# First full version: gated LoRA MLP with residual and adapter-selected token mix, hand-synchronised in raw engine blocks with split-precision matmuls and streamed weights

A Trainium2 kernel in raw Bass, reviewed for correctness before it was run.

## The reference

~~~python
import numpy as np
import jax
import jax.numpy as jnp
def _softmax(x, axis=-1):
    return jax.nn.softmax(x, axis=axis)
def _gelu(x):
    return jax.nn.gelu(x, approximate=True)
def _silu(x):
    return jax.nn.silu(x)
def _sigmoid(x):
    return jax.nn.sigmoid(x)
def _layernorm(x, axis=-1, eps=1e-05):
    m = jnp.mean(x, axis=axis, keepdims=True)
    v = jnp.var(x, axis=axis, keepdims=True)
    return (x - m) / jnp.sqrt(v + eps)
def _scatter_add(tgt, idx, src, axis=0):
    return tgt.at[idx].add(src)
def _segment_sum(src, seg, n):
    return jax.ops.segment_sum(src, seg, n)
kernel_name = 'mk_cond_resid_d2_seqx_r4_ab3681'
def setup_inputs(seed: int=0):
    np.random.seed(seed)
    _w = jnp.asarray
    def _rec_inputs():
        import jax
        import jax.numpy as jnp
        _rk = jax.random.key(seed)
        x = -0.0003929 + 0.9999 * jax.random.normal(jax.random.fold_in(_rk, 1), (64, 64, 512), jnp.float32)
        _lenS = 64 - jax.random.randint(jax.random.fold_in(_rk, 7), (64,), 0, max(1, 64 // 4) + 1, jnp.int32)
        _lenS2 = 64 - jax.random.randint(jax.random.fold_in(_rk, 8), (64,), 0, max(1, 64 // 4) + 1, jnp.int32)
        itok_B_0_7 = jax.random.randint(jax.random.fold_in(_rk, 11), (64,), 0, 8, jnp.int32)
        return (x, itok_B_0_7)
    x, itok_B_0_7 = _rec_inputs()
    def _L0_cond_setup():
        import jax, jax.numpy as jnp
        import numpy as np
        def _lora_linear(x, W, A, B, adapter_indices):
            base = jnp.einsum('bsd,df->bsf', x, W)
            Ai = A[adapter_indices]
            Bi = B[adapter_indices]
            lora = jnp.einsum('bsr,brf->bsf', jnp.einsum('bsd,bdr->bsr', x, Ai), Bi)
            return base + lora
        key = jax.random.key(seed)
        ks = jax.random.split(key, 10)
        H, I, N, R = (512, 2048, 8, 16)
        B, S = (4, 512)
        std_h = 1.0 / np.sqrt(H)
        std_i = 1.0 / np.sqrt(I)
        x = jax.random.normal(ks[0], (B, S, H), dtype=jnp.float32)
        adapter_indices = jax.random.randint(ks[1], (B,), 0, N, dtype=jnp.int32)
        Wg = jax.random.normal(ks[2], (H, I), dtype=jnp.float32) * std_h
        Wu = jax.random.normal(ks[3], (H, I), dtype=jnp.float32) * std_h
        Wd = jax.random.normal(ks[4], (I, H), dtype=jnp.float32) * std_i
        Ag = jax.random.normal(ks[5], (N, H, R), dtype=jnp.float32) * std_h
        Bg = jnp.zeros((N, R, I), dtype=jnp.float32) + 0.01
        Au = jax.random.normal(ks[6], (N, H, R), dtype=jnp.float32) * std_h
        Bu = jnp.zeros((N, R, I), dtype=jnp.float32) + 0.01
        Ad = jax.random.normal(ks[7], (N, I, R), dtype=jnp.float32) * std_i
        Bd = jnp.zeros((N, R, H), dtype=jnp.float32) + 0.01
        return {'x': x, 'Wg': Wg, 'Wu': Wu, 'Wd': Wd, 'Ag': Ag, 'Bg': Bg, 'Au': Au, 'Bu': Bu, 'Ad': Ad, 'Bd': Bd, 'adapter_indices': adapter_indices}
    _L0_cond_all = _L0_cond_setup()
    _L0_cond_in = {k: v for k, v in _L0_cond_all.items() if k in ('Wg', 'Wu', 'Wd', 'Ag', 'Bg', 'Au', 'Bu', 'Ad', 'Bd')}
    del _L0_cond_all
    def _L1_cond_setup():
        import jax, jax.numpy as jnp
        import numpy as np
        B, C, D, T, N_SUBJECTS = (128, 64, 64, 512, 8)
        key = jax.random.key(seed)
        kx, ks, kw = jax.random.split(key, 3)
        x = jax.random.normal(kx, (B, C, T), dtype=jnp.float32)
        subjects = jax.random.randint(ks, (B,), 0, N_SUBJECTS, dtype=jnp.int64)
        weights = jax.random.normal(kw, (N_SUBJECTS, C, D), dtype=jnp.float32) * (1.0 / C ** 0.5)
        return {'x': x, 'subjects': subjects, 'weights': weights}
    _L1_cond_all = _L1_cond_setup()
    _L1_cond_in = {k: v for k, v in _L1_cond_all.items() if k in ('weights',)}
    del _L1_cond_all
    return {'x': x, 'itok_B_0_7': itok_B_0_7, 'L0_cond_Wg': _L0_cond_in['Wg'], 'L0_cond_Wu': _L0_cond_in['Wu'], 'L0_cond_Wd': _L0_cond_in['Wd'], 'L0_cond_Ag': _L0_cond_in['Ag'], 'L0_cond_Bg': _L0_cond_in['Bg'], 'L0_cond_Au': _L0_cond_in['Au'], 'L0_cond_Bu': _L0_cond_in['Bu'], 'L0_cond_Ad': _L0_cond_in['Ad'], 'L0_cond_Bd': _L0_cond_in['Bd'], 'L1_cond_weights': _L1_cond_in['weights']}
def reference(x, itok_B_0_7, L0_cond_Wg, L0_cond_Wu, L0_cond_Wd, L0_cond_Ag, L0_cond_Bg, L0_cond_Au, L0_cond_Bu, L0_cond_Ad, L0_cond_Bd, L1_cond_weights):
    import jax
    import jax.numpy as jnp
    def _L0_cond_ref(x, Wg, Wu, Wd, Ag, Bg, Au, Bu, Ad, Bd, adapter_indices):
        import jax, jax.numpy as jnp
        import numpy as np
        def _lora_linear(x, W, A, B, adapter_indices):
            base = jnp.einsum('bsd,df->bsf', x, W)
            Ai = A[adapter_indices]
            Bi = B[adapter_indices]
            lora = jnp.einsum('bsr,brf->bsf', jnp.einsum('bsd,bdr->bsr', x, Ai), Bi)
            return base + lora
        gate = _lora_linear(x, Wg, Ag, Bg, adapter_indices)
        up = _lora_linear(x, Wu, Au, Bu, adapter_indices)
        h = jax.nn.silu(gate) * up
        return _lora_linear(h, Wd, Ad, Bd, adapter_indices)
    def _L1_cond_ref(x, subjects, weights):
        import jax, jax.numpy as jnp
        import numpy as np
        B, C, D, T, N_SUBJECTS = (128, 64, 64, 512, 8)
        w = weights[subjects]
        out = jnp.einsum('bct,bcd->bdt', x, w)
        return out
    x = x + _L0_cond_ref(x, L0_cond_Wg, L0_cond_Wu, L0_cond_Wd, L0_cond_Ag, L0_cond_Bg, L0_cond_Au, L0_cond_Bu, L0_cond_Ad, L0_cond_Bd, itok_B_0_7)
    x = x + _L1_cond_ref(x, itok_B_0_7, L1_cond_weights)
    return x
_drawn_inputs = setup_inputs
def setup_inputs(seed=0):
    import zlib
    import numpy as np
    out = dict(_drawn_inputs(seed))
    spreads = {'L0_cond_Bg': (0.009999999776482582, 0.2),
     'L0_cond_Bu': (0.009999999776482582, 0.2),
     'L0_cond_Bd': (0.009999999776482582, 0.2)}
    factors = {}
    for name, (base, spread) in spreads.items():
        noise = np.random.default_rng([zlib.crc32(name.encode()), seed]).standard_normal(out[name].shape)
        drawn = base * np.exp(spread * noise) if base else spread * noise
        out[name] = jnp.asarray(drawn.astype(out[name].dtype))
    for name, factor in factors.items():
        out[name] = (out[name] * factor).astype(out[name].dtype)
    return out
~~~

## The kernel

A first version; none has passed the check yet.

The kernel computes both residual layers for 8 groups of 512 tokens. It streams 16 packed weight chunks per group through two slots and splits the fp32 operands of the MLP and LoRA matmuls into float32r high and low parts, so that three fast matmuls stand in for one fp32 matmul; the token mix stays a plain fp32 matmul. LoRA is done for all adapters at once, with an `is_equal` mask keeping the right 16 of 128 rank rows. The loop is software-pipelined: each chunk prepares the next chunk's weights, and the first four chunks of a group finish the previous group (LoRA down, residual, mix, store) and project the next group's LoRA input.

~~~python
from contextlib import ExitStack
import concourse.bass as bass
from concourse import mybir
F32 = mybir.dt.float32
F32R = mybir.dt.float32r
I32 = mybir.dt.int32
ALU = mybir.AluOpType
ACT = mybir.ActivationFunctionType
P = 128
BATCH, SEQ, D, I = 64, 64, 512, 2048
ADAPTERS, RANK = 8, 16
TOK = 512
GROUPS = BATCH * SEQ // TOK
TILES = TOK // P
PER = TOK // SEQ
KT = D // P
CHUNKS = I // P
HEAD = 4
GW = (KT + 1) * P
DW = D + P
PACK = 2 * GW + DW
def cond_resid_kernel(nc, x, xt, idx, packed, a_gu, b_d, w1, row_adapter, out):
    ctx = ExitStack()
    with ctx:
        def sb(name, shape, dt=F32):
            return ctx.enter_context(nc.sbuf_tensor(name, shape, dt))
        def sem(name):
            return ctx.enter_context(nc.semaphore(name))
        raw = [sb(f"raw{i}", [P, PACK]) for i in range(2)]
        w_hi = [sb(f"w_hi{i}", [P, PACK], F32R) for i in range(2)]
        w_lo = [sb(f"w_lo{i}", [P, PACK], F32R) for i in range(2)]
        xt_raw = sb("xt_raw", [P, KT * TOK])
        xt_hi = [sb(f"xt_hi{i}", [P, KT * TOK], F32R) for i in range(2)]
        xt_lo = [sb(f"xt_lo{i}", [P, KT * TOK], F32R) for i in range(2)]
        a_raw = sb("a_raw", [P, KT * 2 * P])
        a_hi = sb("a_hi", [P, KT * 2 * P], F32R)
        a_lo = sb("a_lo", [P, KT * 2 * P], F32R)
        bd_raw = sb("bd_raw", [P, D])
        bd_hi = sb("bd_hi", [P, D], F32R)
        bd_lo = sb("bd_lo", [P, D], F32R)
        t_f = sb("t_f", [P, TOK])
        t_hi = [[sb(f"t_hi{u}{i}", [P, TOK], F32R) for i in range(2)] for u in range(2)]
        t_lo = [[sb(f"t_lo{u}{i}", [P, TOK], F32R) for i in range(2)] for u in range(2)]
        td_f = sb("td_f", [P, TOK])
        td_hi = sb("td_hi", [P, TOK], F32R)
        td_lo = sb("td_lo", [P, TOK], F32R)
        act_g = sb("act_g", [P, TOK])
        h_f = sb("h_f", [P, TOK])
        h_hi = [sb(f"h_hi{i}", [P, TOK], F32R) for i in range(2)]
        h_lo = [sb(f"h_lo{i}", [P, TOK], F32R) for i in range(2)]
        x1 = sb("x1", [P, TILES, D])
        y = sb("y", [P, TILES, D])
        mix = sb("mix", [P, TILES, P])
        idx_i = sb("idx_i", [P, BATCH], I32)
        idx_f = sb("idx_f", [P, BATCH])
        row_ad = sb("row_ad", [P, 1])
        mask = sb("mask", [P, BATCH])
        gate_ps = ctx.enter_context(nc.psum_tensor("gate_ps", [P, TOK], F32))
        up_ps = ctx.enter_context(nc.psum_tensor("up_ps", [P, TOK], F32))
        td_ps = ctx.enter_context(nc.psum_tensor("td_ps", [P, TOK], F32))
        misc_ps = ctx.enter_context(nc.psum_tensor("misc_ps", [P, TOK], F32))
        out_ps = [ctx.enter_context(nc.psum_tensor(f"out_ps{j}", [P, D], F32)) for j in range(TILES)]
        const_in = sem("const_in")
        raw_in = [sem(f"raw_in{i}") for i in range(2)]
        xt_in = sem("xt_in")
        x_in = sem("x_in")
        mix_in = sem("mix_in")
        y_out = [sem(f"y_out{j}") for j in range(TILES)]
        hi_done = {n: sem(f"hi_{n}") for n in "gud"}
        lo_done = {n: sem(f"lo_{n}") for n in "gud"}
        const_hi = sem("const_hi")
        const_lo = sem("const_lo")
        mask_done = sem("mask_done")
        mix_zero = sem("mix_zero")
        xt_hi_done = sem("xt_hi_done")
        xt_lo_done = sem("xt_lo_done")
        gate_done = sem("gate_done")
        up_done = sem("up_done")
        down_done = sem("down_done")
        silu_done = sem("silu_done")
        h_done = sem("h_done")
        h_hi_done = sem("h_hi_done")
        h_lo_done = sem("h_lo_done")
        t_done = sem("t_done")
        t_masked = sem("t_masked")
        t_hi_done = sem("t_hi_done")
        t_lo_done = sem("t_lo_done")
        td_done = sem("td_done")
        td_masked = sem("td_masked")
        td_hi_done = sem("td_hi_done")
        td_lo_done = sem("td_lo_done")
        out_done = sem("out_done")
        x1_done = sem("x1_done")
        mixed = sem("mixed")
        y_done = sem("y_done")
        COLS = {"g": (0, GW), "u": (GW, 2 * GW), "d": (2 * GW, PACK)}
        def run_groups(eng, chunk, first, last):
            def head(g, par, fin, prep):
                for c in range(HEAD):
                    chunk(g, par, c, c % 2, fin, prep)
            def rest(g, par):
                with eng.Fori(0, (CHUNKS - HEAD) // 2) as p:
                    for k in range(2):
                        chunk(g, par, p * 2 + (HEAD + k), k, False, False)
            first()
            head(0, 0, False, True)
            with eng.Fori(0, GROUPS // 2 - 1) as it:
                rest(it * 2, 0)
                head(it * 2 + 1, 1, True, True)
                rest(it * 2 + 1, 1)
                head(it * 2 + 2, 0, True, True)
            rest(GROUPS - 2, 0)
            head(GROUPS - 1, 1, True, False)
            rest(GROUPS - 1, 1)
            last()
        block = ctx.enter_context(nc.Block())
        @block.sync
        def _(sp):
            for s in range(2):
                sp.dma_start(raw[s][:, :], packed[s]).then_inc(raw_in[s], 16)
            with sp.Fori(0, GROUPS * CHUNKS // 2 - 1) as p:
                c = sp.snap(((p + 1) * 2) % CHUNKS)
                for k in range(2):
                    sp.wait_ge(lo_done["d"], p * 2 + k + 1)
                    sp.dma_start(raw[k][:, :], packed[bass.ds(c + k, 1)].rearrange("a p n -> (a p) n"))\
                      .then_inc(raw_in[k], 16)
        @block.gpsimd
        def _(pool):
            pool.memset(mix[:, :, :], 0.0).then_inc(mix_zero, 1)
            pool.dma_start(xt_raw[:, :], xt[0]).then_inc(xt_in, 16)
            pool.wait_ge(const_in, 16 * 5)
            pool.wait_ge(mix_zero, 1)
            def load(g, first):
                if not first:
                    pool.wait_ge(y_done, g * TILES)
                src = x[0] if first else x[bass.ds(g, 1)].rearrange("a p j d -> (a p) j d")
                pool.dma_start(x1[:, :, :], src).then_inc(x_in, 16)
                for b in range(PER):
                    q = SEQ * (b % 2)
                    n = pool.value_load(idx_i[0:1, b:b + 1] if first else idx_i[0:1, bass.ds(g * PER + b, 1)],
                                        min_val=0, max_val=ADAPTERS - 1)
                    pool.dma_start(mix[q:q + SEQ, b // 2, q:q + SEQ],
                                   w1[bass.ds(n, 1)].rearrange("a c d -> (a c) d")).then_inc(mix_in, 16)
            def load_next_xt(g, at):
                pool.wait_ge(xt_lo_done, g)
                pool.wait_ge(xt_hi_done, g)
                pool.dma_start(xt_raw[:, :], at).then_inc(xt_in, 16)
            def store(g):
                for j in range(TILES):
                    pool.wait_ge(y_done, g * TILES + (j + 1))
                    dst = out[g] if isinstance(g, int) else out[bass.ds(g, 1)].rearrange("a p j d -> (a p) j d")
                    pool.dma_start(dst[:, j, :], y[:, j, :]).then_inc(y_out[j], 16)
            load(0, True)
            load_next_xt(1, xt[1])
            with pool.Fori(1, GROUPS - 1) as g:
                store(g - 1)
                load(g, False)
                load_next_xt(g + 1, xt[bass.ds(g + 1, 1)].rearrange("a p n -> (a p) n"))
            store(GROUPS - 2)
            load(GROUPS - 1, False)
            store(GROUPS - 1)
            for j in range(TILES):
                pool.wait_ge(y_out[j], 16 * GROUPS)
        @block.scalar
        def _(act):
            act.dma_start(a_raw[:, :], a_gu).then_inc(const_in, 16)
            act.dma_start(bd_raw[:, :], b_d).then_inc(const_in, 16)
            act.dma_start(row_ad[:, :], row_adapter).then_inc(const_in, 16)
            act.dma_start(idx_i[0:SEQ, :], idx.partition_broadcast(SEQ)).then_inc(const_in, 16)
            act.dma_start(idx_i[SEQ:P, :], idx.partition_broadcast(SEQ)).then_inc(const_in, 16)
            def weights_hi(n, s, slot, first=False):
                a, b = COLS[n]
                if n == "g" or first:
                    act.wait_ge(raw_in[slot], 16 * (slot + 1) if first else (s + 2 - slot) * 8)
                if not first:
                    act.wait_ge({"g": gate_done, "u": up_done, "d": down_done}[n], s - 1)
                act.activation(w_hi[slot][:, a:b], raw[slot][:, a:b], ACT.Copy).then_inc(hi_done[n], 1)
            def split_xt(g, par):
                act.wait_ge(xt_in, g * 16 + 16)
                act.activation(xt_hi[par][:, :], xt_raw[:, :], ACT.Copy).then_inc(xt_hi_done, 1)
            def t_part(g, par, u):
                act.wait_ge(t_masked, g * 2 + (u + 1))
                act.activation(t_hi[u][par][:, :], t_f[:, :], ACT.Copy).then_inc(t_hi_done, 1)
            def chunk(g, par, c, cpar, fin, prep):
                s = g * CHUNKS + c
                nxt = (cpar + 1) % 2
                first = isinstance(c, int) and isinstance(g, int) and g == 0 and c == 0
                if first:
                    for n in "gud":
                        weights_hi_1(n)
                else:
                    weights_hi("g", s + 1, nxt)
                if prep and isinstance(c, int) and c == 3:
                    t_part(g + 1, 1 - par, 0)
                act.wait_ge(gate_done, s + 1)
                if not first:
                    act.wait_ge(h_done, s)
                act.activation(act_g[:, :], gate_ps[:, :], ACT.Silu).then_inc(silu_done, 1)
                if fin and isinstance(c, int) and c == 0:
                    act.wait_ge(td_masked, g)
                    act.activation(td_hi[:, :], td_f[:, :], ACT.Copy).then_inc(td_hi_done, 1)
                if not first:
                    weights_hi("u", s + 1, nxt)
                    weights_hi("d", s + 1, nxt)
                if prep and isinstance(c, int) and c == 2:
                    split_xt(g + 1, 1 - par)
                if prep and isinstance(c, int) and c == 3:
                    t_part(g + 1, 1 - par, 1)
                act.wait_ge(h_done, s + 1)
                act.activation(h_hi[cpar][:, :], h_f[:, :], ACT.Copy).then_inc(h_hi_done, 1)
            def weights_hi_1(n):
                a, b = COLS[n]
                act.wait_ge(raw_in[1], 16)
                act.activation(w_hi[1][:, a:b], raw[1][:, a:b], ACT.Copy).then_inc(hi_done[n], 1)
            def first():
                act.wait_ge(const_in, 16 * 5)
                act.activation(a_hi[:, :], a_raw[:, :], ACT.Copy).then_inc(const_hi, 1)
                act.activation(bd_hi[:, :], bd_raw[:, :], ACT.Copy).then_inc(const_hi, 1)
                split_xt(0, 0)
                for n in "gud":
                    a, b = COLS[n]
                    act.wait_ge(raw_in[0], 16)
                    act.activation(w_hi[0][:, a:b], raw[0][:, a:b], ACT.Copy).then_inc(hi_done[n], 1)
                t_part(0, 0, 0)
                t_part(0, 0, 1)
            def last():
                act.wait_ge(td_masked, GROUPS)
                act.activation(td_hi[:, :], td_f[:, :], ACT.Copy).then_inc(td_hi_done, 1)
            run_groups(act, chunk, first, last)
        @block.vector
        def _(dve):
            def lo(dst, src, hi):
                return dve.tensor_tensor(dst, src, hi.bitcast(F32), ALU.subtract)
            def weights_lo(n, s, slot):
                a, b = COLS[n]
                dve.wait_ge(hi_done[n], s + 1)
                lo(w_lo[slot][:, a:b], raw[slot][:, a:b], w_hi[slot][:, a:b]).then_inc(lo_done[n], 1)
            def split_xt(g, par):
                dve.wait_ge(xt_hi_done, g + 1)
                lo(xt_lo[par][:, :], xt_raw[:, :], xt_hi[par][:, :]).then_inc(xt_lo_done, 1)
            def masked(dst, src, g):
                m = mask[:, g * PER:(g + 1) * PER] if isinstance(g, int) else mask[:, bass.ds(g * PER, PER)]
                return dve.tensor_tensor(dst[:, :].rearrange("p (b t) -> p b t", t=SEQ),
                                         src[:, :].rearrange("p (b t) -> p b t", t=SEQ),
                                         m.unsqueeze(2).to_broadcast([P, PER, SEQ]), ALU.mult)
            def t_mask(g, par, u, first=False):
                dve.wait_ge(t_done, g * 2 + (u + 1))
                if not (first and u == 0):
                    dve.wait_ge(t_hi_done, g * 2 + u)
                masked(t_f, misc_ps, g).then_inc(t_masked, 1)
            def t_part(g, par, u):
                dve.wait_ge(t_hi_done, g * 2 + (u + 1))
                lo(t_lo[u][par][:, :], t_f[:, :], t_hi[u][par][:, :]).then_inc(t_lo_done, 1)
            def td_mask(g):
                dve.wait_ge(td_done, g + 1)
                masked(td_f, td_ps, g).then_inc(td_masked, 1)
            def td_part(g):
                dve.wait_ge(td_hi_done, g + 1)
                lo(td_lo[:, :], td_f[:, :], td_hi[:, :]).then_inc(td_lo_done, 1)
            def make_x1(g, j):
                if j == 0:
                    dve.wait_ge(x_in, g * 16 + 16)
                dve.wait_ge(out_done, g * TILES + (j + 1))
                dve.tensor_tensor(x1[:, j, :], out_ps[j][:, :], x1[:, j, :], ALU.add).then_inc(x1_done, 1)
            def make_y(g, j):
                dve.wait_ge(mixed, g * TILES + (j + 1))
                if not (isinstance(g, int) and g == 0):
                    dve.wait_ge(y_out[j], g * 16)
                dve.tensor_tensor(y[:, j, :], misc_ps[:, :], x1[:, j, :], ALU.add).then_inc(y_done, 1)
            def first():
                dve.wait_ge(const_in, 16 * 5)
                dve.tensor_copy(idx_f[:, :], idx_i[:, :]).then_inc(mask_done, 1)
                dve.wait_ge(mask_done, 1)
                dve.tensor_scalar(mask[:, :], idx_f[:, :], row_ad[:, 0:1], None, ALU.is_equal)\
                   .then_inc(mask_done, 1)
                dve.wait_ge(const_hi, 1)
                lo(a_lo[:, :], a_raw[:, :], a_hi[:, :]).then_inc(const_lo, 1)
                dve.wait_ge(const_hi, 2)
                lo(bd_lo[:, :], bd_raw[:, :], bd_hi[:, :]).then_inc(const_lo, 1)
                split_xt(0, 0)
                for n in "gud":
                    weights_lo(n, 0, 0)
                dve.wait_ge(mask_done, 2)
                for u in range(2):
                    t_mask(0, 0, u, True)
                    t_part(0, 0, u)
            def chunk(g, par, c, cpar, fin, prep):
                s = g * CHUNKS + c
                nxt = (cpar + 1) % 2
                at = c if isinstance(c, int) else -1
                weights_lo("g", s + 1, nxt)
                if fin and at == 0:
                    td_mask(g - 1)
                if fin and at == 1:
                    make_y(g - 1, 0)
                if fin and at == 2:
                    make_y(g - 1, 3)
                if prep and at == 3:
                    t_mask(g + 1, 1 - par, 0)
                    t_part(g + 1, 1 - par, 0)
                weights_lo("u", s + 1, nxt)
                if fin and at == 0:
                    td_part(g - 1)
                if fin and at == 1:
                    make_y(g - 1, 1)
                weights_lo("d", s + 1, nxt)
                if prep and at == 2:
                    split_xt(g + 1, 1 - par)
                if prep and at == 3:
                    t_mask(g + 1, 1 - par, 1)
                    t_part(g + 1, 1 - par, 1)
                dve.wait_ge(silu_done, s + 1)
                dve.wait_ge(up_done, s + 1)
                if not (isinstance(g, int) and g == 0 and at == 0):
                    dve.wait_ge(h_hi_done, s)
                dve.tensor_tensor(h_f[:, :], up_ps[:, :], act_g[:, :], ALU.mult).then_inc(h_done, 1)
                dve.wait_ge(h_hi_done, s + 1)
                lo(h_lo[cpar][:, :], h_f[:, :], h_hi[cpar][:, :]).then_inc(h_lo_done, 1)
                if fin and at == 0:
                    for j in range(TILES):
                        make_x1(g - 1, j)
                if fin and at == 1:
                    make_y(g - 1, 2)
            def last():
                td_mask(GROUPS - 1)
                td_part(GROUPS - 1)
                for j in range(TILES):
                    make_x1(GROUPS - 1, j)
                for j in range(TILES):
                    make_y(GROUPS - 1, j)
            run_groups(dve, chunk, first, last)
        @block.tensor
        def _(pe):
            def three(ps, st, mv, start, stop):
                pe.matmul(ps, st[0], mv[0], start=start, stop=False)
                pe.matmul(ps, st[0], mv[1], start=False, stop=False)
                return pe.matmul(ps, st[1], mv[0], start=False, stop=stop)
            def cols(pair, a, b):
                return pair[0][:, a:b], pair[1][:, a:b]
            def project(ps, n, u, slot, par):
                w, xp = (w_hi[slot], w_lo[slot]), (xt_hi[par], xt_lo[par])
                a = COLS[n][0]
                for k in range(KT):
                    three(ps[:, :], cols(w, a + k * P, a + k * P + P), cols(xp, k * TOK, k * TOK + TOK),
                          k == 0, False)
                return three(ps[:, :], cols(w, a + KT * P, a + KT * P + P),
                             (t_hi[u][par][:, :], t_lo[u][par][:, :]), False, True)
            def gate(s, slot, g, par, first=False, lora=False):
                pe.wait_ge(lo_done["g"], s + 1)
                if lora:
                    pe.wait_ge(t_lo_done, g * 2 + 2)
                if not first:
                    pe.wait_ge(silu_done, s)
                project(gate_ps, "g", 0, slot, par).then_inc(gate_done, 1)
            def up(s, slot, par, first=False):
                pe.wait_ge(lo_done["u"], s + 1)
                if not first:
                    pe.wait_ge(h_done, s)
                project(up_ps, "u", 1, slot, par).then_inc(up_done, 1)
            def down(s, slot, start, stop):
                pe.wait_ge(lo_done["d"], s + 1)
                pe.wait_ge(h_lo_done, s + 1)
                w, h = (w_hi[slot], w_lo[slot]), (h_hi[slot], h_lo[slot])
                a = COLS["d"][0]
                m = three(td_ps[:, :], cols(w, a + D, a + D + P), cols(h, 0, TOK), start, stop)
                if stop:
                    m.then_inc(td_done, 1)
                for j in range(TILES):
                    m = three(out_ps[j][:, :], cols(h, j * P, j * P + P), cols(w, a, a + D), start, False)
                m.then_inc(down_done, 1)
            def lora_down(g):
                pe.wait_ge(td_lo_done, g + 1)
                for j in range(TILES):
                    three(out_ps[j][:, :], cols((td_hi, td_lo), j * P, j * P + P), cols((bd_hi, bd_lo), 0, D),
                          False, True).then_inc(out_done, 1)
            def mix_tile(g, j):
                if j == 0:
                    pe.wait_ge(mix_in, (g + 1) * (16 * PER))
                pe.wait_ge(x1_done, g * TILES + (j + 1))
                if j:
                    pe.wait_ge(y_done, g * TILES + j)
                pe.matmul(misc_ps[:, :], mix[:, j, :], x1[:, j, :], start=True, stop=True).then_inc(mixed, 1)
            def lora_a(g, par, u):
                if u == 0:
                    pe.wait_ge(xt_lo_done, g + 1)
                    if not (isinstance(g, int) and g == 0) and not (isinstance(g, int) and g == 1):
                        pe.wait_ge(y_done, (g - 1) * TILES)
                if not (isinstance(g, int) and g == 0 and u == 0):
                    pe.wait_ge(t_masked, g * 2 + u)
                for k in range(KT):
                    a = (k * 2 + u) * P
                    m = three(misc_ps[:, :], cols((a_hi, a_lo), a, a + P),
                              cols((xt_hi[par], xt_lo[par]), k * TOK, k * TOK + TOK), k == 0, k == KT - 1)
                m.then_inc(t_done, 1)
            def first():
                pe.wait_ge(const_lo, 2)
                for u in range(2):
                    lora_a(0, 0, u)
            def chunk(g, par, c, cpar, fin, prep):
                s = g * CHUNKS + c
                at = c if isinstance(c, int) else -1
                begin = isinstance(g, int) and g == 0 and at == 0
                gate(s, cpar, g, par, first=begin, lora=at == 0)
                if fin and at in (1, 2):
                    mix_tile(g - 1, 0 if at == 1 else 3)
                if at == 0:
                    if fin:
                        down(s - 1, 1 - cpar, False, True)
                else:
                    if fin and at == 1:
                        pe.wait_ge(x1_done, g * TILES)
                        pe.wait_ge(td_masked, g)
                    down(s - 1, 1 - cpar, at == 1, False)
                if fin and at == 1:
                    mix_tile(g - 1, 1)
                if prep and at == 3:
                    lora_a(g + 1, 1 - par, 1)
                up(s, cpar, par, first=begin)
                if fin and at == 0:
                    lora_down(g - 1)
                if fin and at == 1:
                    mix_tile(g - 1, 2)
                if prep and at == 2:
                    lora_a(g + 1, 1 - par, 0)
            def last():
                down(GROUPS * CHUNKS - 1, 1, False, True)
                lora_down(GROUPS - 1)
                for j in range(TILES):
                    mix_tile(GROUPS - 1, j)
            run_groups(pe, chunk, first, last)
def kernel(x, itok_B_0_7, L0_cond_Wg, L0_cond_Wu, L0_cond_Wd, L0_cond_Ag, L0_cond_Bg, L0_cond_Au,
           L0_cond_Bu, L0_cond_Ad, L0_cond_Bd, L1_cond_weights):
    import numpy as np
    import concourse.bacc as bacc
    from concourse.bass_utils import run_bass_kernel_spmd
    ar = np.ascontiguousarray
    xf = np.asarray(x).reshape(GROUPS, TOK, D)
    def rows(w):
        return np.asarray(w).reshape(KT, P, CHUNKS, P).transpose(2, 1, 0, 3).reshape(CHUNKS, P, KT * P)
    def lora_b(b):
        return np.asarray(b).reshape(P, CHUNKS, P).transpose(1, 0, 2)
    def lora_a(a, n):
        return np.asarray(a).transpose(1, 0, 2).reshape(n, P, P)
    arrays = {
        "x": ar(xf.reshape(GROUPS, TILES, P, D).transpose(0, 2, 1, 3)),
        "xt": ar(xf.reshape(GROUPS, TOK, KT, P).transpose(0, 3, 2, 1).reshape(GROUPS, P, KT * TOK)),
        "idx": ar(np.asarray(itok_B_0_7)),
        "packed": ar(np.concatenate([
            rows(L0_cond_Wg), lora_b(L0_cond_Bg), rows(L0_cond_Wu), lora_b(L0_cond_Bu),
            np.asarray(L0_cond_Wd).reshape(CHUNKS, P, D), lora_a(L0_cond_Ad, CHUNKS)], axis=2)),
        "a_gu": ar(np.stack([lora_a(L0_cond_Ag, KT), lora_a(L0_cond_Au, KT)], axis=1)
                   .transpose(2, 0, 1, 3).reshape(P, KT * 2 * P)),
        "b_d": ar(np.asarray(L0_cond_Bd).reshape(P, D)),
        "w1": ar(np.asarray(L1_cond_weights)),
        "row_adapter": (np.arange(P) // RANK).astype(np.float32).reshape(P, 1),
    }
    nc = bacc.Bacc("TRN2", target_bir_lowering=False, num_devices=1)
    args = [nc.dram_tensor(n, a.shape, mybir.dt.from_np(a.dtype), kind="ExternalInput").ap()
            for n, a in arrays.items()]
    out = nc.dram_tensor("y_out_dram", (GROUPS, P, TILES, D), F32, kind="ExternalOutput").ap()
    cond_resid_kernel(nc, *args, out)
    r = run_bass_kernel_spmd(nc, [arrays], core_ids=[0])
    y = r.results[0]["y_out_dram"]
    return y.transpose(0, 2, 1, 3).reshape(BATCH, SEQ, D)
~~~

## The check

The check is the build for the chip, then a run in the instruction-level simulator with its race detector on. The run must end, and the outputs must be finite and agree with the reference within bounds. The ways it can end:

A. it passes
B. a data race: two accesses to the same memory (SBUF, PSUM or DRAM) that nothing orders, a PSUM bank conflict among them
C. a semaphore race: a wait that different increments can meet, or an increment or clear that is not ordered with a wait and can change what the wait sees
D. deadlock or hang: instructions wait on each other for ever, whether the build finds the cycle, the simulator stops, or the run times out
E. NaN or inf turns up in an output or on the way
F. wrong values: finite, but they differ from the reference by more than the check allows
G. a read of memory that was never written or still holds another tile's data, or an access out of bounds
H. the build refuses the kernel: no space, an operand or instruction that the hardware rules do not allow, or a check of the builder such as low-precision accumulation
I. the chip stops the program with an error

## The review, before the run

**Weight stream: `raw`, `w_hi`, `w_lo` (least trusted).** SP loads `raw[0]` and `raw[1]` once. It then runs `sp.Fori(0, GROUPS * CHUNKS // 2 - 1)`, which is 63 trips with one load per slot. The Pool loop `Fori(1, GROUPS - 1)`, followed by an explicit `load(GROUPS - 1, False)`, shows that the end bound is exclusive. Each slot therefore gets 64 loads, 128 chunks in all, and `raw_in[0]` and `raw_in[1]` both end at 64·16 = 1024.

Reuse inside the stream is sound. A reload waits on `lo_done["d"]`, which follows all hi and lo reads of that slot. An overwrite of `w_hi` waits on `gate_done`, `up_done` or `down_done` of the chunk two back.

The consumer prefetches one chunk ahead. In `chunk`, ACT runs `weights_hi("g", s + 1, nxt)` on every non-first chunk and waits for `raw_in[slot]` at `(s + 2 - slot) * 8`, with `s` already advanced.
- Chunk 2, slot 0: 32, two loads, correct.
- Chunk 127, slot 1 (asked for while s = 126): 128·8 = 1024, met exactly.
- Chunk 128, slot 0 (asked for while s = 127): 130·8 = 1040, a 65th load that SP never issues.

Nothing guards the last trip. `rest(GROUPS - 1, 1)` uses the same `Fori` body as every other group, and `fin` and `prep` do not gate the weight prefetch.

ACT therefore stops before the last Silu. DVE stops in `weights_lo("g", 128, 0)`, waiting for `hi_done["g"] >= 129`. PE can finish `gate(127)`, `down(126)` and `up(127)`. In `last()` it then waits for `lo_done["d"] >= 128`, which was met in chunk 126, and for `h_lo_done >= 128`, which never comes. Pool waits in its final `store` for `y_done`. No engine can free another.

**Earlier deadlocks.** None found.
- Start-up: `lora_a`, `t_mask`, `t_part` alternate through `t_done`, `t_masked`, `t_hi_done` without a cycle.
- Group heads: at chunk 2, `split_xt(g+1)` needs Pool's xt load. That load sits behind `store(g-1)` and `y_done >= 4g`. `make_y(g-1, 3)` precedes the split on DVE, and `mix_tile(g-1, 3)` needs only `gate` before it on PE.

**PSUM.** Eight one-bank tensors fill eight banks.
- `gate_ps` is protected by `silu_done`, `up_ps` by `h_done`.
- `td_ps` and `out_ps` restart only after `td_masked >= g` and `x1_done >= 4g`.
- `misc_ps` is shared by `lora_a` and `mix_tile`. It is ordered by `t_masked`, `y_done`, and the chunk-0 gate's wait on `t_lo_done`.
- Each accumulation group has its bank to itself, so no start flag clears another group's bits.

**SBUF hand-offs.**
- `h_hi` is rewritten after `down_done >= s`; `h_lo` after `up_done >= s + 1`, which follows `down(s-1)` on PE.
- `act_g` and `h_f` are guarded by `h_done` and `h_hi_done`.
- `xt_raw` is reloaded after both xt semaphores.
- `x1` and `mix` are reloaded after all four `y_done` of the group.
- `y` is rewritten after `y_out[j]`.
- DVE read-after-write pairs (idx to mask, `t_f` to `t_lo`, `x1` to `y`) each have a semaphore path.

**DMA semaphores.** `const_in` is waited at 80 for five loads. `mix_in` is waited at 128 per group for eight loads. The others have one transfer in flight. No partial count can pass a wait.

**Space and initialisation.** SBUF use is about 158 KiB per partition. `mix` is zeroed before its diagonal blocks land, ordered by `mix_zero`.

**Layouts and numerics.** The packing of `rows`, `lora_b`, `lora_a` and `a_gu` matches the column slices. Mask row p is adapter p // 16. `mix[c, d]` as stationary gives the required `bct,bcd->bdt`. Dropping the lo·lo product is harmless. No DVE instruction takes two PSUM inputs.

**Residual doubts.** A builder rule on float32r operands or on register expressions in waits could fire first. A race missed above is also possible.

A 1%, B 3%, C 1%, D 89%, E 1%, F 1%, G 1%, H 3%, I 0%.

Forecast: D.

## The result

The version failed with a data race.

~~~text
RaceCondition: Single-core race (core 0)
WRITE(t_f) without proper synchronization with prior op READ(t_f) which is DVE instruction #10, but this WRITE is only synchronized with DVE instructions through #9.
Prior Instruction I-1092 : DVE TensorTensor wait:S[t_hi_done]>=1 out=[dt.float32r@t_lo00_set:[[512, 128], [1, 512]]] in=[dt.float32@t_f_set:[[512, 128], [1, 512]], dt.float32@t_hi00_set:[[512, 128], [1, 512]]] op=AluOpType.subtract  update:S[t_lo_done]++1
Current Instruction I-1095 : DVE TensorTensor wait:S[t_hi_done]>=1 out=[dt.float32@t_f_set:[[512, 128], [1, 512]]] in=[dt.float32@misc_ps_set:[[512, 128], [1, 512]], dt.float32@mask_set:[[64, 128], [1, 8], [0, 64]]] op=AluOpType.mult  update:S[t_masked]++1
~~~

## The repair

A later version passed the same check. Against the failing version:

~~~diff
--- before.py
+++ after.py
@@ -15,6 +15,7 @@
 PER = TOK // SEQ
 KT = D // P
 CHUNKS = I // P
+STEPS = GROUPS * CHUNKS
 HEAD = 4
 GW = (KT + 1) * P
 DW = D + P
@@ -98,10 +99,12 @@
             def head(g, par, fin, prep):
                 for c in range(HEAD):
                     chunk(g, par, c, c % 2, fin, prep)
-            def rest(g, par):
-                with eng.Fori(0, (CHUNKS - HEAD) // 2) as p:
+            def rest(g, par, end=0):
+                with eng.Fori(0, (CHUNKS - HEAD) // 2 - end) as p:
                     for k in range(2):
                         chunk(g, par, p * 2 + (HEAD + k), k, False, False)
+                for c in range(CHUNKS - 2 * end, CHUNKS):
+                    chunk(g, par, c, c % 2, False, False)
             first()
             head(0, 0, False, True)
             with eng.Fori(0, GROUPS // 2 - 1) as it:
@@ -111,7 +114,7 @@
                 head(it * 2 + 2, 0, True, True)
             rest(GROUPS - 2, 0)
             head(GROUPS - 1, 1, True, False)
-            rest(GROUPS - 1, 1)
+            rest(GROUPS - 1, 1, end=1)
             last()
         block = ctx.enter_context(nc.Block())
         @block.sync
@@ -184,11 +187,12 @@
             def chunk(g, par, c, cpar, fin, prep):
                 s = g * CHUNKS + c
                 nxt = (cpar + 1) % 2
-                first = isinstance(c, int) and isinstance(g, int) and g == 0 and c == 0
+                first = isinstance(s, int) and s == 0
+                more = not (isinstance(s, int) and s == STEPS - 1)
                 if first:
                     for n in "gud":
                         weights_hi_1(n)
-                else:
+                elif more:
                     weights_hi("g", s + 1, nxt)
                 if prep and isinstance(c, int) and c == 3:
                     t_part(g + 1, 1 - par, 0)
@@ -199,7 +203,7 @@
                 if fin and isinstance(c, int) and c == 0:
                     act.wait_ge(td_masked, g)
                     act.activation(td_hi[:, :], td_f[:, :], ACT.Copy).then_inc(td_hi_done, 1)
-                if not first:
+                if not first and more:
                     weights_hi("u", s + 1, nxt)
                     weights_hi("d", s + 1, nxt)
                 if prep and isinstance(c, int) and c == 2:
@@ -246,13 +250,15 @@
             def t_mask(g, par, u, first=False):
                 dve.wait_ge(t_done, g * 2 + (u + 1))
                 if not (first and u == 0):
-                    dve.wait_ge(t_hi_done, g * 2 + u)
+                    dve.wait_ge(t_lo_done, g * 2 + u)
                 masked(t_f, misc_ps, g).then_inc(t_masked, 1)
             def t_part(g, par, u):
                 dve.wait_ge(t_hi_done, g * 2 + (u + 1))
                 lo(t_lo[u][par][:, :], t_f[:, :], t_hi[u][par][:, :]).then_inc(t_lo_done, 1)
             def td_mask(g):
                 dve.wait_ge(td_done, g + 1)
+                if not (isinstance(g, int) and g == 0):
+                    dve.wait_ge(td_lo_done, g)
                 masked(td_f, td_ps, g).then_inc(td_masked, 1)
             def td_part(g):
                 dve.wait_ge(td_hi_done, g + 1)
@@ -288,7 +294,9 @@
                 s = g * CHUNKS + c
                 nxt = (cpar + 1) % 2
                 at = c if isinstance(c, int) else -1
-                weights_lo("g", s + 1, nxt)
+                more = not (isinstance(s, int) and s == STEPS - 1)
+                if more:
+                    weights_lo("g", s + 1, nxt)
                 if fin and at == 0:
                     td_mask(g - 1)
                 if fin and at == 1:
@@ -298,12 +306,14 @@
                 if prep and at == 3:
                     t_mask(g + 1, 1 - par, 0)
                     t_part(g + 1, 1 - par, 0)
-                weights_lo("u", s + 1, nxt)
+                if more:
+                    weights_lo("u", s + 1, nxt)
                 if fin and at == 0:
                     td_part(g - 1)
                 if fin and at == 1:
                     make_y(g - 1, 1)
-                weights_lo("d", s + 1, nxt)
+                if more:
+                    weights_lo("d", s + 1, nxt)
                 if prep and at == 2:
                     split_xt(g + 1, 1 - par)
                 if prep and at == 3:
@@ -312,7 +322,7 @@
                 dve.wait_ge(silu_done, s + 1)
                 dve.wait_ge(up_done, s + 1)
                 if not (isinstance(g, int) and g == 0 and at == 0):
-                    dve.wait_ge(h_hi_done, s)
+                    dve.wait_ge(h_lo_done, s)
                 dve.tensor_tensor(h_f[:, :], up_ps[:, :], act_g[:, :], ALU.mult).then_inc(h_done, 1)
                 dve.wait_ge(h_hi_done, s + 1)
                 lo(h_lo[cpar][:, :], h_f[:, :], h_hi[cpar][:, :]).then_inc(h_lo_done, 1)
~~~

## Which parts matter

Each of these was run through the same check:

- only the part of the repair at lines 18 to 105 (from `HEAD = 4`) of the failing version: failed with a data race, as before
- only the part of the repair at lines 249 to 256 (from `dve.wait_ge(t_hi_done, g * 2 + u)`) of the failing version: deadlocked ("DeadlockException: Deadlock detected! / simulate(): machine quiescent with 43 timeline(s) still parked — deadlock: /   core 0 I-1055: parked on SemWait { wait: SyncWait { sync_type: semaphore, id: 101, ant_name: Some("raw_in0"), wait_mode: sem_ge_reg, wait_value: None, wait_reg: Some("Activation_tmp_1052") }, receive_overhead_ns: 4 }")
- the repair without its part at lines 191 to 202 (from `else:`) of the failing version: deadlocked ("DeadlockException: Deadlock detected! / simulate(): machine quiescent with 40 timeline(s) still parked — deadlock: /   core 0 I-1081: parked on SemWait { wait: SyncWait { sync_type: semaphore, id: 101, ant_name: Some("raw_in0"), wait_mode: sem_ge_imm, wait_value: Some(1040), wait_reg: None }, receive_overhead_ns: 4 }")
- the repair without its part at lines 249 to 256 (from `dve.wait_ge(t_hi_done, g * 2 + u)`) of the failing version: failed with a data race, as before
- the repair without its part at lines 306 to 315 (from `weights_lo("d", s + 1, nxt)`) of the failing version: deadlocked ("DeadlockException: Deadlock detected! / simulate(): machine quiescent with 43 timeline(s) still parked — deadlock: /   core 0 I-1084: parked on SemWait { wait: SyncWait { sync_type: semaphore, id: 126, ant_name: Some("h_done"), wait_mode: sem_ge_imm, wait_value: Some(128), wait_reg: None }, receive_overhead_ns: 8 }")

## Why

**The fault.** `t_f` is one buffer shared by both LoRA inputs (u = 0 and u = 1), and it has two readers. ACT copies it to `t_hi`. DVE's `t_part` then reads it again in `lo(t_lo[u][par][:, :], t_f[:, :], t_hi[u][par][:, :]).then_inc(t_lo_done, 1)`. The next `t_mask` overwrites it after `dve.wait_ge(t_hi_done, g * 2 + u)`, which covers only ACT's read.

**The message, counted out.** DVE's compute instructions in `first()`, from one:
- #1 and #2: index copy and mask.
- #3 to #5: `a_lo`, `bd_lo`, `xt_lo`.
- #6 to #8: the three weight splits.
- #9: `t_mask` for u = 0.
- #10: `t_part` for u = 0, which reads `t_f`.

The next one, `t_mask` for u = 1, writes `t_f`. It has two waits. `t_hi_done >= 1` comes from ACT, which had waited for `t_masked >= 1`, that is #9. `t_done >= 2` comes from PE's `lora_a(0, 0, 1)`, which also waited only for `t_masked >= 1`. Both paths reach #9 and no further, as the tool says: "only synchronized with DVE instructions through #9". Nothing has observed `t_lo_done`. The checker does not count DVE program order as synchronisation.

By the code, the u = 1 overwrite has the same gap in every later group. The u = 0 overwrite was already ordered, since PE's chunk-0 gate waits for `t_lo_done` at `g * 2 + 2` before the next group's `lora_a`. Neither statement was run on its own.

**What removes the race.** `dve.wait_ge(t_lo_done, g * 2 + u)` makes the overwrite wait for the DVE read to complete. It loses nothing, because `t_part` itself waits for the matching `t_hi_done`. This is a real ordering. The repair without lines 249 to 256 raced as before. Those lines alone removed the race and exposed a second fault.

**The second fault, a deadlock.** ACT's prefetch in chunk 127 asks for chunk 128 with `weights_hi("g", s + 1, nxt)`. It stands before that chunk's Silu and waits for `raw_in[0]` at (128 + 2)·8 = 1040. SP's loop has by then ended, with 64 loads and 1024. The run without the ACT guard at 191 to 202 parks on `raw_in0` at 1040.

The `more` guards cure this. They need `s` to be a Python integer, so `rest(..., end=1)` unrolls the last two chunks. The DVE guards are needed too. With the part at 306 to 315 missing, DVE's `weights_lo("d", ...)` stands before the chunk-127 product that raises `h_done` to 128, and it waits for a 129th `hi_done["d"]` that the guarded ACT no longer makes. ACT, at the end of chunk 127, waits for `h_done >= 128`.

**What looks redundant.** The h wait (`h_hi_done` to `h_lo_done`) appears unnecessary: `up_done >= s + 1` follows `down(s-1)` on PE, which waits for `h_lo_done >= s`. The run with only lines 249 to 256 kept the old h wait and no race was reported before it stopped. The added `td_lo_done` wait also looks covered, through `lora_down`, but it sits in the same part as the `t_lo_done` change and was not run alone. The rewritten `first` test means the same as before.

## On a chip

The race may do no harm on a chip: the Trainium skill's PSUM page calls the VectorE queue strict FIFO, and its "VectorE: DVE Perf Modes" page draws the next op as issuing after the earlier one's last input is consumed, though it adds that a next op that is not held starts earlier. That page measures stale reads after same-engine writes, not an overwrite after a read, so this is not settled. The deadlock hidden behind the race would hang a chip too, by the code's own counts, since the 65th load of slot 0 is never issued.

## The review in hindsight

The review found a real fault with exact numbers: the 1040 on `raw_in0` appears in a later run. It was not the first failure, because the race lies in `first()`, before any chunk runs.

The gap lies beside the line "DVE read-after-write pairs (idx to mask, `t_f` to `t_lo`, `x1` to `y`) each have a semaphore path." That line is true: it checked that `t_lo` reads a finished `t_f`. The review never asked what holds the next write of `t_f` back until that read is done. The start-up line, "`lora_a`, `t_mask`, `t_part` alternate through `t_done`, `t_masked`, `t_hi_done` without a cycle", looked only for cycles.

Listing the readers of `t_f` would have shown it. There are two, ACT's copy and DVE's `lo`, and `t_mask` names only the first one's semaphore. The only wait on `t_lo_done` anywhere is PE's gate in chunk 0, which comes after both `t_mask` calls of its group.

The same test applied to `h_f` passes, through `up_done`, but the review gave `h_done` and `h_hi_done` as the guards of `act_g` and `h_f`, and neither covers the DVE read of `h_f`. Having found a certain hang at the end, the review gave a race 3%, although a race missed anywhere before chunk 127 could be met first.

## What to carry to other kernels

For each reused buffer, list every reader, including reads by the engine that will overwrite it, and find a semaphore path (or, where reader and writer are one engine, an explicit drain) from each read to the next write; the checker does not count program order on DVE as either. With a high/low split the low half re-reads the source after the high half, so the overwrite must wait for the low half's semaphore unless another path already covers it. Finding a deadlock late in a kernel does not settle how it fails first: here a race in the prologue was reported before it.
